# A change to a kernel

A Trainium2 kernel in Tile. Each change is traced through the code before it is run; then its result is given, and at the end why.

## The inputs

From the reference program:

~~~python
kernel_name = 'mk_rec_standalone_d1_rec_5a0562'
def setup_inputs(seed: int = 0):
    np.random.seed(seed)
    _w = jnp.asarray
    def _rec_inputs():
        import jax
        import jax.numpy as jnp
        _rk = jax.random.key(seed)
        r_x = -0.000520686 + 1.00062 * jax.random.normal(jax.random.fold_in(_rk, 1), (1024, 64, 16), jnp.float32)
        return r_x
    r_x = _rec_inputs()
    def _L0_rec_setup():
        import jax, jax.numpy as jnp
        import numpy as np
        B, F, E = (2048, 64, 16)
        CROSS = [128, 128, 128]
        def _cin_forward(x, Ws, bs, fc_w, fc_b, split_half=True):
            x0 = x
            h = x
            xs = []
            n = len(Ws)
            for i in range(n):
                z = jnp.einsum('bfe,bge->bfge', x0, h)
                Bn, f0, fh, e = z.shape
                z = z.reshape(Bn, f0 * fh, e)
                y = jnp.einsum('oc,bce->boe', Ws[i], z) + bs[i][None, :, None]
                if split_half and i != n - 1:
                    half = y.shape[1] // 2
                    x_i, h = (y[:, :half, :], y[:, half:, :])
                else:
                    x_i, h = (y, y)
                xs.append(x_i)
            pooled = jnp.sum(jnp.concatenate(xs, axis=1), axis=2)
            return pooled @ fc_w.T + fc_b
        key = jax.random.key(seed)
        ks = jax.random.split(key, 16)
        x = jax.random.normal(ks[0], (B, F, E), dtype=jnp.float32)
        prev = F
        ws, bs = ([], [])
        fc_in = 0
        for i, out_ch in enumerate(CROSS):
            in_ch = F * prev
            s = 1.0 / np.sqrt(in_ch)
            ws.append(jax.random.uniform(ks[1 + 2 * i], (out_ch, in_ch), jnp.float32, -s, s))
            bs.append(jax.random.uniform(ks[2 + 2 * i], (out_ch,), jnp.float32, -s, s))
            if i != len(CROSS) - 1:
                out_ch //= 2
            prev = out_ch
            fc_in += prev
        sfc = 1.0 / np.sqrt(fc_in)
        fc_w = jax.random.uniform(ks[10], (1, fc_in), jnp.float32, -sfc, sfc)
        fc_b = jax.random.uniform(ks[11], (1,), jnp.float32, -sfc, sfc)
        return {'x': x, 'W0': ws[0], 'b0': bs[0], 'W1': ws[1], 'b1': bs[1], 'W2': ws[2], 'b2': bs[2], 'fc_w': fc_w, 'fc_b': fc_b}
    _L0_rec_all = _L0_rec_setup()
    _L0_rec_in = {k: v for k, v in _L0_rec_all.items() if k in ('W0', 'b0', 'W1', 'b1', 'W2', 'b2', 'fc_w', 'fc_b', )}
    del _L0_rec_all
    return {
        "r_x": r_x,
        "L0_rec_W0": _L0_rec_in["W0"],
        "L0_rec_b0": _L0_rec_in["b0"],
        "L0_rec_W1": _L0_rec_in["W1"],
        "L0_rec_b1": _L0_rec_in["b1"],
        "L0_rec_W2": _L0_rec_in["W2"],
        "L0_rec_b2": _L0_rec_in["b2"],
        "L0_rec_fc_w": _L0_rec_in["fc_w"],
        "L0_rec_fc_b": _L0_rec_in["fc_b"],
    }
~~~

## The kernel

This version passes the check below.

~~~python
from contextlib import ExitStack
import concourse.bass as bass
import concourse.tile as tile
from concourse import mybir
from concourse._compat import with_exitstack
F32 = mybir.dt.float32
AF = mybir.ActivationFunctionType
ALU = mybir.AluOpType
AX = mybir.AxisListType
F = 64
E = 16
B = 1024
CB = 32
N = CB * E
H2 = N // 2
CUT = 24
NCH = B // CB
NI = 4
NJ = 4
NT = NI * NJ
XR = 128 + NI
EXT = 96
HEAD = [2, 3, 0, 1]
NF = len(HEAD)
KEPT = HEAD[-2:]
NV = 260
QS = 16.0
NZ = 14
SPAN = 31
NPAIR = NCH // 2 - 3
GROUPS = [(j, i) for j in range(2) for i in range(NI)]
LATE = 4
FIRST = 7
LAST = 6
ROWS = {**{g: g for g in range(7)}, "plain": 7}
@with_exitstack
def cin_kernel(ctx, tc, xra, xrb, xrd, wh, w0r, w1h, w2t, wx1, wx0, vec, lin, out):
    nc = tc.nc
    ctx.enter_context(tc.manual_schedule())
    const = ctx.enter_context(tc.tile_pool(name="const", bufs=1))
    xp = ctx.enter_context(tc.tile_pool(name="xp", bufs=3))
    sp = ctx.enter_context(tc.tile_pool(name="sp", bufs=2))
    ps = ctx.enter_context(tc.tile_pool(name="ps", bufs=2, space=bass.MemoryType.PSUM))
    dr = ctx.enter_context(tc.tile_pool(name="dr", bufs=1, space=bass.MemoryType.DRAM))
    halves = [slice(0, F), slice(F, 128)]
    turns = {"acc": [0, 1, 2, 3], "set": [4, 5], "y": [6, 7]}
    def bank(name, where, shape=(128, N)):
        if isinstance(where, str):
            n = turns[where].pop(0)
            turns[where].append(n)
        else:
            n = where
        return ps.tile(list(shape), F32, tag=f"bank{n}", name=name, bufs=1)
    def is_turned(k):
        return int(k > 0 and k % 2 == 0)
    def const_tile(name, shape):
        return const.tile(shape, F32, tag=name, name=name)
    blocks = [const_tile(f"z{n}", [128, NI, N]) for n in range(NZ)]
    vacant, left = list(range(NZ)), {}
    def take(uses=1):
        n = vacant.pop(0)
        left[n] = uses
        return n
    def used(n, times=1):
        left[n] -= times
        assert left[n] >= 0
        if left[n] == 0:
            vacant.append(n)
    def flat(n):
        return blocks[n].rearrange("p i n -> p (i n)")
    vs = const_tile("vs", [128, NV])
    fc2, bh1, bh2 = vs[:, 0:1], vs[:, 1:2], vs[0:64, 2:3]
    fcb, fcr = vs[:, 3:4], vs[:, 68:196]
    misc = bank("misc", "acc")
    zeros = nc.const_aps.tensor(0.0, [128, 128])
    for n in (128,) * 5 + (96,):
        nc.tensor.matmul(misc[:, 0:n], zeros, zeros[:, 0:n], start=True, stop=True)
    shift = const_tile("shift", [128, 96])
    nc.gpsimd.memset(shift, 0.0)
    for base in (0, 64, -64):
        nc.gpsimd.affine_select(
            out=shift, in_=shift, compare_op=ALU.not_equal, fill=1.0, base=base,
            pattern=[[-1, 96]], channel_multiplier=1,
        )
    ones = const_tile("ones", [128, 2])
    nc.gpsimd.memset(ones, 0.0)
    nc.gpsimd.memset(ones[0:64, 0:1], 1.0)
    nc.gpsimd.memset(ones[64:128, 1:2], 1.0)
    w_all = const_tile("w_all", [128, NT, 128])
    ws = const_tile("ws", [128, 4, 2 * NI, F])
    v1, v0, dh, dq, dqh = (const_tile(n, [128, F]) for n in ("v1", "v0", "dh", "dq", "dqh"))
    md2 = const_tile("md2", [128, 2, F])
    res = const_tile("res", [128, 128])
    snaps = [const_tile(f"snap{n}", [128, N]) for n in range(4)]
    uu = const_tile("uu", [128, 2, N])
    xas, xbs, xxs, xss, quads = {}, {}, {}, {}, {}
    def load_xa(c, at=slice(0, NI), queues=(nc.sync,)):
        if c not in xas or at.start == 0:
            xas[c] = xp.tile([128, NI, N], F32, tag="xa", name=f"xa_{c}")
        rows = 128 // len(queues)
        for n, queue in enumerate(queues):
            queue.dma_start(
                out=xas[c][rows * n : rows * (n + 1), at, :],
                in_=bass.AP(
                    tensor=xra.tensor, offset=c * XR * N + (at.start + rows * n) * N,
                    ap=[[N, rows], [1, (at.stop - at.start) * N]],
                ),
            )
    def quarter(c, j):
        xbs.setdefault(c, {})[j] = xp.tile([128, N], F32, tag="xb", name=f"xb_{c}_{j}", bufs=9)
        return xbs[c][j]
    def load_xb(c, *js):
        for j in js or range(NJ):
            nc.sync.dma_start(out=quarter(c, j), in_=xrb[c, :, j, :])
    def pair_tile(kept, name, k):
        if k not in kept:
            kept[k] = sp.tile([128, N], F32, tag=name, name=f"{name}_{k}")
        return kept[k]
    def load_xx(k):
        for n in range(2):
            nc.sync.dma_start(out=pair_tile(xxs, "xs", k)[halves[n]], in_=xra[2 * k + n, 0:F])
    def quarter_tile(g, m, tag):
        kept = quads.setdefault(g, {})
        kept[m] = sp.tile([128, N], F32, tag=tag, name=f"quad_{g}_{m}")
        return kept[m]
    def load_quarters(g, *parts, tags=("xx", "d")):
        for m in parts:
            nc.sync.dma_start(out=quarter_tile(g, m, tags[m // 2]), in_=xrd[ROWS[g], m])
    def load_turned(k):
        for n in range(2):
            nc.sync.dma_start(out=pair_tile(xss, "xs", k)[halves[1 - n]], in_=xra[2 * k + n, 0:F])
    def copy_x(c):
        k, x = c // 2, xas[c][:, 0, :]
        nc.scalar.copy(pair_tile(xxs, "xx", k)[halves[c % 2]], x[halves[c % 2]])
    def quad_bank(g, m):
        xbs["quad", g, m] = bank(f"quad_d_{g}_{m}", "y")
        nc.scalar.copy(xbs["quad", g, m], quads[g][m + 1])
    def quad_product(g, m):
        out = quads[g][2 + m // 2]
        nc.vector.tensor_tensor(out, xbs["quad", g, m], quads[g][m], ALU.mult)
    def quad_pair(when, g, m):
        at(when - 2.6, quad_bank, g, m)
        at(when, quad_product, g, m)
    def load_chunk(c):
        load_xa(c)
        load_xb(c)
    c0, c1, c2, c3 = HEAD
    w0b = take()
    w0t = blocks[w0b]
    w2b = [take(), take()]
    w2s = [flat(n) for n in w2b]
    w1b = take()
    w1s = flat(w1b)
    for i in range(NI):
        load_xa(c0, slice(i, i + 1), (nc.sync, nc.scalar) if i == 0 else (nc.sync,))
        nc.sync.dma_start(out=w0t[:, i, :], in_=wh if i == 0 else w0r[:, i - 1, :])
        if i == 0:
            load_xa(c1, slice(0, 1))
    load_xa(c1, slice(1, 4))
    nc.sync.dma_start(out=vs, in_=vec)
    w0s = [w0t[:, i, :].rearrange("p (j v g) -> p j v g", v=2, g=F) for i in range(NI)]
    xb_gps = [quarter("gps", n) for n in range(3)]
    for k in range(2):
        nc.sync.dma_start(out=w2s[k], in_=w2t[k])
    nc.sync.dma_start(out=w1s[:, 0 : 2 * N], in_=w1h[:, 0 : 2 * N])
    load_xa(c2)
    load_xb(c2, 0)
    nc.sync.dma_start(out=w1s[:, 2 * N :], in_=w1h[:, 2 * N :])
    load_xb(c2, 1, 2, 3)
    def shifted(c, j, tag):
        xbs.setdefault(c, {})[j] = bank(f"xp_{c}_{j}", tag)
    def shift_pair(c, js):
        for r, j in enumerate(js):
            for h in range(2):
                at = 4 * j + 3 + 16 * h
                nc.tensor.matmul(
                    xbs[c][j][halves[h]], shift[halves[r], at : at + F],
                    xas[c][halves[r], 0, :], start=True, stop=True,
                )
    w0p = bank("w0p", "set", (128, 2, NJ, F))
    for j, tag in ((1, "y"), (0, "acc"), (2, "set"), (3, "acc")):
        shifted(c0, j, tag)
    shift_pair(c0, (0, 1))
    shift_pair(c0, (2, 3))
    acc = const_tile("acc", [128, 2, NCH // 2, CB])
    hb = const_tile("hb", [128, NF // 2, N])
    accs, zs, ys = {}, {}, {}
    def new_acc(c, n=N, tag="acc"):
        accs[c] = bank(f"acc_{c}", tag, (128, n))
    def product(c, j, first=0, last=NI, engine=nc.vector, uses=1):
        if first == 0:
            zs[c, j] = take(uses)
        at = slice(first, last)
        engine.tensor_tensor(
            blocks[zs[c, j]][:, at, :], xas[c][:, at, :],
            xbs[c][j].unsqueeze(1).to_broadcast([128, last - first, N]), ALU.mult,
        )
    def half_contract(c, *js, last=None):
        for j in js:
            for i in range(NI):
                nc.tensor.matmul(
                    accs[c][halves[i % 2]], w_all[:, j * NI + i, 0:64], blocks[zs[c, j]][:, i, :],
                    start=(j == 0 and i < 2), stop=(j == last and i > 1),
                )
            used(zs[c, j])
    def half_contract_column(c, i, js):
        for j in js:
            for n in range(2):
                nc.tensor.matmul(
                    accs[c][halves[n]], w_all[:, j * NI + i, 0:64],
                    blocks[zs[c, j]][:, i, n * H2 : (n + 1) * H2],
                    start=(i == 0 and j == js[0]), stop=(i == NI - 1 and j == js[-1]),
                )
            if i == NI - 1:
                used(zs[c, j])
    def keep_h1(c):
        if c != c0:
            h, k = halves[c % 2], c // 2
            nc.scalar.activation(hb[h, k, :], accs[c][halves[0]], AF.Identity, bias=bh1[halves[0]])
            nc.scalar.copy(snaps[k][h], accs[c][halves[1]])
            return
        for n in range(2):
            nc.scalar.activation(
                hb[halves[c % 2], c // 2, n * H2 : (n + 1) * H2], accs[c][halves[n]],
                AF.Identity, bias=bh1[halves[n]],
            )
    def head_q_tile(k, j, i):
        t = j * NI + i
        for c in (2 * k, 2 * k + 1):
            nc.tensor.matmul(
                accs[c][halves[1 - c % 2]], w_all[:, t, 64:128], blocks[zs[c, j]][:, i, :],
                start=(t == 0), stop=False, skip_group_check=True,
            )
            used(zs[c, j])
    def factors(c):
        h, acc_c = halves[c % 2], accs[c]
        q = snaps[3][h]
        nc.scalar.activation(
            q, acc_c[64 - h.start : 128 - h.start], AF.Identity, scale=1.0 / QS
        )
        if c in HEAD:
            nc.vector.tensor_tensor(acc_c[h], acc_c[h], hb[h, c // 2, :], ALU.add)
            nc.vector.tensor_tensor(uu[h, 0, :], acc_c[h], q, ALU.mult)
            return
        nc.vector.scalar_tensor_tensor(uu[h, 0, :], acc_c[h], bh1[h], q, ALU.add, ALU.mult)
    def x_v0x(k, to=1):
        nc.vector.scalar_tensor_tensor(
            uu[:, to, :], ys[k], cx, (xss if k > 2 else xxs)[k], ALU.add, ALU.mult
        )
    def sums(k, rows=slice(0, 128), of=slice(0, 2), half=slice(0, CB), at=None):
        nc.vector.tensor_reduce(
            acc[rows, of, k, half],
            uu[rows, of if at is None else at, E * half.start : E * half.stop].rearrange("p k (b e) -> p k b e", e=E),
            AX.X,
            ALU.add,
        )
    def h1_weights(i):
        nc.vector.tensor_tensor(
            w_all[:, i:NT:NI, 0:64], w0s[i][:, :, 0, :], w0p[:, i % 2], ALU.add
        )
    def on_chip(c, j, n):
        nc.scalar.copy(xb_gps[n], xbs[c][j])
        xbs[c][j] = xb_gps[n]
    new_acc(c0, H2)
    shifted(c1, 0, "acc")
    shifted(c1, 3, "y")
    shift_pair(c1, (0, 3))
    nc.scalar.copy(w0p[:, 0], w0s[0][:, :, 1, :])
    h1_weights(0)
    on_chip(c0, 1, 0)
    for i in range(NI):
        for j in (0, 2, 3):
            product(c0, j, i, i + 1)
        product(c0, 1, i, i + 1, engine=nc.gpsimd)
        for n in ((1,), (2, 3), (), ())[i]:
            nc.scalar.copy(w0p[:, n % 2], w0s[n][:, :, 1, :])
            h1_weights(n)
        if i == 0:
            on_chip(c1, 3, 1)
        if i == 2:
            used(w0b)
            for j in (1, 2):
                shifted(c1, j, "y")
            shift_pair(c1, (1, 2))
            on_chip(c1, 2, 2)
        half_contract_column(c0, i, (1, 0, 2, 3) if i else (0, 2, 1, 3))
    new_acc(c1)
    load_xa(c3)
    load_xb(c3, 0, 3, 1, 2)
    fv2 = const_tile("fv2", [128, 32])
    nc.scalar.activation(fv2, fc2.to_broadcast([128, 32]), AF.Identity, scale=QS)
    keep_h1(c0)
    for j in (3, 2):
        product(c1, j, engine=nc.gpsimd)
    product(c1, 0, 0, 2)
    product(c1, 0, 2, 4)
    product(c1, 1)
    v2b = take()
    v2r = flat(v2b)[:, 0:1024].rearrange("p (n c) -> p n c", n=2)
    v2t = res[:, 0:F]
    for n in range(2):
        pv = bank(f"pv2_{n}", ("set", "y")[n])
        for k in range(4):
            nc.tensor.matmul(
                pv[32 * k : 32 * k + 32], fv2, w2s[n][:, k * 512 : (k + 1) * 512],
                start=True, stop=True,
                tile_position=(0, 32 * k),
            )
        nc.vector.transpose(v2r[:, n, :], pv)
        used(w2b[n])
        if n == 0:
            half_contract(c1, 0, 3)
    v2q = v2r.rearrange("p n (s r) -> p (n s) r", r=32)[:, :, 0]
    for h in range(2):
        at = slice(32 * h, 32 * h + 32)
        nc.vector.tensor_copy(v2t[halves[h], at], v2q[halves[h]])
        nc.scalar.copy(v2t[halves[1 - h], at], v2q[halves[h]])
    used(v2b)
    half_contract(c1, 1)
    mb = take()
    m_sb = blocks[mb]
    pms = [
        bank(f"pm_{m}", tag)
        for m, tag in enumerate(("acc", "set", "y", "y"))
    ]
    for m in (0, 1):
        for n in range(2):
            for h in range(2):
                nc.tensor.matmul(
                    pms[m + 2 * n][halves[h ^ n]], v2t[halves[h]],
                    w1s[halves[h], (2 * m + n) * N : (2 * m + n + 1) * N], start=True, stop=True,
                )
    used(w1b)
    cx = const_tile("cx", [128, 1])
    pcx = bank("pcx", "acc", (128, 1))
    for to in halves:
        nc.tensor.matmul(pcx[to], v2t[0:64], bh2, start=True, stop=True)
    half_contract(c1, 2, last=2)
    for m in (0, 2, 1, 3):
        nc.scalar.copy(m_sb[:, m, :], pms[m])
    md = dr.tile([EXT, EXT, F], F32, tag="md", name="md")
    row = EXT * F
    def m_ap(f1, f2, dims):
        return bass.AP(tensor=md.tensor, offset=md.offset + f1 * row + f2 * F, ap=dims)
    m_rows = m_sb.rearrange("p m c -> p (m c)")
    for half, queue in enumerate((nc.sync, nc.scalar)):
        queue.dma_start(
            out=m_ap(0, 32 * half, [[row, F], [1, 32 * F]]), in_=m_rows[halves[half]]
        )
    nc.sync.dma_start(out=m_ap(64, 32, [[row, 32], [1, 32 * F]]), in_=m_rows[64:96])
    nc.sync.dma_start(out=m_ap(32, 64, [[row, 32], [1, 32 * F]]), in_=m_rows[32:64])
    nc.sync.dma_start(out=m_ap(64, 64, [[row, 32], [1, 4 * F]]), in_=m_rows[0:32, 0 : 4 * F])
    nc.sync.dma_start(
        out=m_ap(64, 68, [[row, 4], [4 * F, 7], [1, 4 * F]]),
        in_=m_rows[0:4, 4 * F :].rearrange("p (k c) -> p k c", c=4 * F),
    )
    linear = const_tile("linear", [128, 384])
    nc.sync.dma_start(
        out=linear, in_=bass.AP(tensor=lin.tensor, offset=lin.offset, ap=[[0, 128], [1, 384]])
    )
    used(mb)
    xb2 = bank(f"xp_{c2}_{NJ - 1}", "set")
    nc.scalar.copy(xb2, xbs[c2][NJ - 1])
    xbs[c2][NJ - 1] = xb2
    for j in (0, 1):
        xb3 = bank(f"xp_{c3}_{j}", "y")
        nc.scalar.copy(xb3, xbs[c3][j])
        xbs[c3][j] = xb3
    nc.scalar.activation(cx, pcx, AF.Identity, scale=1.0 / QS)
    keep_h1(c1)
    for c in KEPT:
        copy_x(c)
    new_acc(c2)
    for j in range(NJ):
        product(c2, j, uses=1 + NI)
    product(c3, NJ - 1, engine=nc.gpsimd, uses=1 + NI)
    nc.gpsimd.tensor_tensor(
        ws[:, 0], w_all[:, 8:16, 0:64], w_all[:, 0:8, 0:64], ALU.subtract
    )
    half_contract(c2, *range(NJ), last=3)
    msb = take()
    ms = flat(msb).rearrange("p (v t g) -> p v t g", v=2, g=F)
    nc.gpsimd.memset(ms[halves[0], 1, NI - 1], 0.0)
    def skewed(f1, f2, dims):
        at = len(dims) - 2
        return m_ap(f1, f2, dims[:at] + [[row + F, F]] + dims[at:])
    queues = (nc.sync, nc.scalar)
    def read_columns(j, queue, half):
        n = NI - (j == half == 0)
        queue.dma_start(
            out=ms[halves[half], 1, j * NI : j * NI + n],
            in_=skewed(0, 16 * half + 4 * j + 3, [[row, n], [1, F]]),
        )
    def read_rows(js, queue, half):
        queue.dma_start(
            out=ms[halves[half], 0].rearrange("p (j i) g -> p j (i g)", i=NI)[:, js],
            in_=skewed(
                16 * half + 4 * js.start + 3, 0, [[4 * row, js.stop - js.start], [1, NI * F]]
            ),
        )
    for half, queue in enumerate(queues):
        read_rows(slice(0, 1), queue, half)
        read_columns(0, queue, half)
        read_rows(slice(1, NJ), queue, half)
        for j in range(1, NJ):
            read_columns(j, queue, half)
    new_acc(c3)
    for j in range(NJ - 1):
        product(c3, j, uses=1 + NI)
    keep_h1(c2)
    half_contract(c3, 0, 3, 1, 2, last=2)
    load_xa(4)
    load_xb(4, 3, 0, 1, 2)
    for n, (f1, f2) in enumerate(((0, 32), (32, 0))):
        nc.sync.dma_start(
            out=md2[:, n, :], in_=m_ap(f1, f2, [[0, 4], [row + F, 32], [1, F]])
        )
    def q_weights(j):
        at = slice(j * NI, (j + 1) * NI)
        nc.vector.tensor_tensor(w_all[:, at, 64:128], ms[:, 0, at], ms[:, 1, at], ALU.add)
    keep_h1(c3)
    def add_h1(k, h):
        nc.vector.tensor_tensor(hb[h, k, :], hb[h, k, :], snaps[k][h], ALU.add)
    add_h1(1, halves[1])
    for j in range(2):
        q_weights(j)
    cst = const_tile("cst", [128, 1])
    csl = const_tile("csl", [128, 2])
    turned = const_tile("turned", [128, 2])
    for n in range(2):
        nc.gpsimd.memset(turned[halves[n], n : n + 1], 0.0)
        nc.gpsimd.memset(turned[halves[n], 1 - n : 2 - n], 1.0)
    nc.gpsimd.memset(acc[:, 1, 1, CUT:], 0.0)
    ops = []
    def at(when, fn, *args, **flags):
        ops.append((when, len(ops), fn, args, flags))
    def zipped(when, *columns):
        for n, column in enumerate(columns):
            for m, job in enumerate(column):
                if job is not None:
                    at(when + m + n / len(columns), *job)
    def mm(out, w, rhs, start=False, stop=False):
        nc.tensor.matmul(out, w, rhs, start=start, stop=stop, skip_group_check=True)
    wxs = {}
    def load_wx(v, wx):
        wxs[v] = take()
        nc.sync.dma_start(out=flat(wxs[v]), in_=wx)
    def weigh(v, fc):
        w = flat(wxs[v]).rearrange("p (k c) -> p k c", c=F)
        nc.gpsimd.tensor_tensor(w, w, fc.unsqueeze(1).to_broadcast([128, 32, F]), ALU.mult)
    def add_up(v):
        w = flat(wxs[v]).rearrange("p (k c) -> p k c", c=F)
        nc.vector.tensor_reduce(shift[:, 32 * v : 32 * v + 32], w, AX.X, ALU.add)
        used(wxs[v])
    def place(v, out, scale):
        for m in range(2):
            for h in halves:
                nc.scalar.activation(
                    out[h, 32 * m : 32 * m + 32],
                    shift[halves[m], 32 * v : 32 * v + 32], AF.Identity, scale=scale,
                )
    def turn(to, of):
        for r in range(4):
            nc.scalar.copy(to[32 * r : 32 * r + 32], of[32 * (r ^ 1) : 32 * (r ^ 1) + 32])
    def second(c, j):
        out = bank(f"xp_{c}_{j}", "y")
        nc.scalar.copy(out, xbs[c][j])
        xbs[c][j] = out
    def plain_product(when, c, j):
        at(when - 2.6, second, c, j)
        at(when, product, c, j, uses=NI)
    def new_y(k, where):
        ys[k] = bank(f"y_{k}", where)
    def lane(v, x, outs, far, product, far_outs, far_first=False):
        steps = [
            [(out, v[0], x[0], *rest) for out, *rest in outs],
            [(out, v[1], x[1], cols, False) for out, cols, _ in outs],
            [(out, far, product, *rest) for out, *rest in far_outs],
        ]
        return steps[2:] + steps[:2] if far_first else steps
    def run_lanes(lanes):
        for step in range(3):
            for n in range(2):
                for (row, _), jobs in sorted(lanes.items()):
                    if n >= len(jobs[step]):
                        continue
                    out, w, x, cols, start = jobs[step][n]
                    r = slice(32 * row, 32 * row + 32)
                    mm(out, w[r], x[r, cols], start=start)
    v1s, v0s = ((v, md2[:, n]) for v, n in ((v1, 1), (v0, 0)))
    everything = slice(0, N)
    def plain_bank():
        nc.scalar.copy(ys[0], quads["plain"][1])
    def plain_product_d():
        nc.vector.tensor_tensor(quads["plain"][2], ys[0], quads["plain"][0], ALU.mult)
    def plain_extras():
        xl, xh, d = (quads["plain"][m] for m in range(3))
        lanes = {}
        for row, c in enumerate((0, 1, 4, 5)):
            h, q = c % 2, 1 - c % 2
            lanes[row, q] = lane(
                v1s, (xl, xh), [(accs[c][halves[q]], everything, False)],
                dq, d, [(accs[c][halves[q]], everything, False)], far_first=True,
            )
            lanes[row, h] = lane(
                v0s, (xl, xh), [(ys[c // 2][halves[h]], everything, True)],
                dh, d, [(accs[c][halves[h]], everything, c < 2)],
            )
        run_lanes(lanes)
    def contract(c, j, i, start=False):
        t, z = j * NI + i, blocks[zs[c, j]][:, i, :]
        start = start and t == 0
        for n in range(2):
            m = n ^ (c % 2)
            mm(accs[c][halves[n]], w_all[:, t, 64 * m : 64 * (m + 1)], z, start=start)
        used(zs[c, j])
    def contract_half(c, j, i, n):
        t = j * NI + i
        mm(
            accs[c][halves[n]], w_all[:, t, 64 * (1 - n) : 64 * (2 - n)],
            blocks[zs[c, j]][:, i, :],
        )
        used(zs[c, j], 0.5)
    def contract_all(when, c, start=False):
        for t in range(NT):
            at(when + t, contract, c, t // NI, t % NI, start)
    ROLES = {}
    def pair_bank(p, name):
        if name not in p:
            n = (p["k"] - 3) % 2
            if not ROLES:
                ROLES["even"] = [turns["acc"][m] for m in (0, 1)]
                ROLES["three"] = [*turns["set"], turns["acc"][2]]
                ROLES["odd"] = turns["acc"][3]
            c = (p["k"] - 3) // 2
            if name == "delta":
                where = ROLES["odd"] if n else ROLES["even"][1]
            elif name == "alpha":
                where = ROLES["three"][c % 3] if n else ROLES["even"][0]
            else:
                where = ROLES["three"][(c + 1 + n) % 3]
            p[name] = bank(f"{name}_{p['k']}", where)
        return p[name]
    def alpha(p):
        return pair_bank(p, "alpha")[p["A"]]
    def delta(p):
        return pair_bank(p, "delta")[p["O"]]
    def beta(p):
        return pair_bank(p, "alpha")[p["O"]]
    def gamma(p):
        return pair_bank(p, "gamma")[p["O"]]
    def spare(p):
        return pair_bank(p, "delta")[p["A"]]
    def w_job(p, out, w, t, name, start=False):
        j, i = t // NI % 2, t % NI
        b = p[name][j]
        mm(out(p), w[:, t], blocks[b][:, i, :], start=start)
        used(b)
    FIRST_ROW, SECOND_ROW = GROUPS[:NI], GROUPS[NI:]
    def w_run(p, out, w, name, start=False, at_t=0, order=GROUPS):
        return [
            (w_job, p, out, w, j * NI + i + at_t, name, start and n == 0)
            for n, (j, i) in enumerate(order)
        ]
    def p1_run(p, order, start=True):
        return w_run(p, alpha, wq_all, "X", start, order=order)
    def p7_run(p, order, start=True):
        return w_run(p, delta, s3, "T3", start, order=order)
    wh_all, wq_all = w_all[:, :, 0:64], w_all[:, :, 64:128]
    s1, s2, s3, s4 = (ws[:, n] for n in range(4))
    def w_product(p, c, j, name, uses, engine=nc.vector, of=slice(0, NI)):
        if of.start == 0:
            p.setdefault(name, {})[j % 2] = take(uses)
        engine.tensor_tensor(
            blocks[p[name][j % 2]][:, of], xas[c][:, of],
            xbs[c][j].unsqueeze(1).to_broadcast([128, of.stop - of.start, N]), ALU.mult,
        )
    def w_both(p, j):
        bank = xbs[p["b"]][j + 2]
        nc.vector.tensor_tensor(bank, bank, xbs[p["b"]][j], ALU.add)
        xbs[p["b"]][j] = bank
    def w_mix(p, j, out, in0, in1, first=0, last=NI):
        p.setdefault(out, {})
        if j not in p[out]:
            p[out][j] = p["X"][j] if j and p["k"] > 3 else take(9)
        o, x, y = p[out][j], p[in0][j], p[in1][j]
        if in1 == "B21" and j == p["k"] % 2 ^ 1:
            nc.gpsimd.dma_start(out=blocks[o], in_=blocks[y], accum_op=ALU.add)
            return
        nc.gpsimd.tensor_tensor(
            *(blocks[b][:, first:last] for b in (o, x, y)),
            ALU.subtract if in1 == "T3" else ALU.add,
        )
        if last < NI:
            return
        for b in (x, y):
            if b != o:
                used(b)
    def snap_p1(p):
        nc.scalar.copy(beta(p), alpha(p))
    def snap_u2(p):
        nc.scalar.activation(p["t"][p["O"]], alpha(p), AF.Identity, bias=bh1[p["A"]])
    def snap_p7(p):
        nc.scalar.copy(p["hs"][p["A"]], delta(p))
    def w_hb(p):
        to = p["hs"] if p["late"] else p["t"]
        nc.vector.scalar_tensor_tensor(
            to[p["A"]], alpha(p), bh1[p["A"]], p["hs"][p["A"]], ALU.add, ALU.add
        )
    def w_ha(p):
        rows = p["O"] if p["late"] else slice(0, 128)
        nc.vector.tensor_tensor(p["hs"][rows], p["delta"][rows], p["t"][rows], ALU.add)
    def snap_spare(p):
        nc.scalar.copy(hb[p["A"], 0, :], spare(p))
    def w_qb(p):
        nc.vector.tensor_tensor(alpha(p), alpha(p), hb[p["A"], 0, :], ALU.add)
    def w_uu(p):
        nc.vector.scalar_tensor_tensor(
            uu[:, 0], p["alpha"], 1.0 / QS, p["hs"], ALU.mult, ALU.mult
        )
    def make_pair(t, p, when, mixed):
        a, b = p["a"], p["b"]
        for when, c, j, name, uses in (
            (when[0], b, 2, "B22", 5), (when[1], b, 0, None, 0), (when[2], b, 0, "T3", 9),
            (when[3], a, 0, "X", 5), (when[4], b, 3, "B22", 5), (when[5], b, 1, None, 0),
            (when[6], b, 1, "T3", 9), (when[7], a, 1, "X", 13 if p["k"] > 3 else 5), (when[8], a, 2, "B21", 5),
            (when[9], a, 3, "B21", 5),
        ):
            if name is None:
                at(t + when, w_both, p, j)
                continue
            if name == "B21" and j == 2 and p["k"] == 3:
                at(t + when, w_product, p, c, j, name, uses, engine=nc.gpsimd)
                continue
            if name != "T3":
                ahead = 3.3 if p["k"] > 4 and name == "B22" and j == 2 else 2.7
                if p["k"] == 3 and name == "X" and j == 1:
                    ahead = 10.9
                    at(t + when - ahead, second, c, j)
                    at(t + when - 0.4, w_product, p, c, j, name, uses, of=slice(0, NI // 2))
                    at(t + when + 0.05, w_product, p, c, j, name, uses, of=slice(NI // 2, NI))
                    continue
                at(t + when - ahead, second, c, j)
            at(t + when, w_product, p, c, j, name, uses)
        t2, t1, t4 = ("T2", "X", "T3"), ("T3", "B22", "T2"), ("T2", "T2", "B21")
        for when, j, names in zip(
            mixed, (0, 1, 1, 0, 1, 1, 0), (t2, (*t2, 0, 2), (*t2, 2), t1, t1, t4, t4)
        ):
            if names == t4 and j and p["k"] % 2:
                at(t + when - 1.5, w_mix, p, j, *names, 0, 2)
                names = (*t4, 2)
            at(t + when, w_mix, p, j, *names)
        at(t + 29, lambda: used(p["B21"][p["k"] % 2 ^ 1]))
    def p4_run(p):
        order = SECOND_ROW + FIRST_ROW if p["k"] % 2 else GROUPS
        return w_run(p, delta, wh_all, "T2", at_t=2 * NI, order=order)
    def first_fill(p):
        return p4_run(p)[-LATE : -LATE // 2]
    def second_fill(p):
        return p4_run(p)[-LATE // 2 :]
    def late_run(p, out=alpha, first=0, last=2 * NI):
        return w_run(p, out, s4, "B22", out is gamma)[first:last]
    def pair_lanes(lanes, r, n, tiles):
        xl, xh, da, db = tiles
        y, cols = ys[r["k"]], {"A": r["k"] % 2, "O": 1 - r["k"] % 2}
        b_main, b_other = (spare, alpha) if r["late"] else (alpha, spare)
        for chunk, side, main, other, own, there in (
            ("b", "A", b_main, b_other, 2 * n + 1, 2 * n), ("a", "O", beta, delta, 2 * n, 2 * n + 1),
        ):
            late = r["late"] and chunk == "b"
            lanes[own, cols[side]] = lane(
                v1s, (xl, xh), [(main(r), everything, late)],
                dqh if late else dq, da, [(main(r), everything, False)],
            )
            lanes[there, cols[side]] = lane(
                v0s, (xl, xh), [(y[r[side]], everything, True)],
                dh, db, [(other(r), everything, chunk == "b" and not late)],
            )
    def joint_extras(q, p):
        tiles, lanes = [quads[p["k"] // 2 - 2][m] for m in range(4)], {}
        for n, r in enumerate((q, p)):
            ys[r["k"]] = pair_bank(r, "y")
            pair_lanes(lanes, r, n, tiles)
        run_lanes(lanes)
    def window(t, p, a_column, o_column, p1, p7, u2):
        zipped(t, *(a_column, o_column)[:: -1 if p["k"] % 2 else 1])
        at(t + p1 - 0.4, snap_p1, p)
        at(t + p7 - 0.2, snap_p7, p)
        at(t + u2 - 0.4, snap_u2, p)
    def first_window(t, p, after, left):
        window(
            t, p,
            p1_run(p, GROUPS) + left[1][:2] + w_run(p, alpha, s2, "T2")
            + left[1][2:] + w_run(p, alpha, s1, "T3"),
            p7_run(p, GROUPS) + left[0][:2]
            + w_run(p, beta, wq_all, "B21", False, 2 * NI) + left[0][2:]
            + p1_run(after, FIRST_ROW) + p4_run(p)[:-LATE],
            8, 8, 18,
        )
    def a_leads(t, p, before, after):
        window(
            t, p,
            p1_run(p, SECOND_ROW, False) + first_fill(before) + w_run(p, alpha, s2, "T2")
            + second_fill(before)
            + w_run(p, alpha, s1, "T3") + p7_run(after, FIRST_ROW),
            p7_run(p, GROUPS) + late_run(before) + w_run(p, beta, wq_all, "B21", False, 2 * NI)
            + p4_run(p)[:-LATE],
            4, 8, 14,
        )
        at(t + 15.9, joint_extras, before, p)
        at(t + 24, snap_spare, p)
    def o_leads(t, p, before, after):
        cross = w_run(p, beta, wq_all, "B21", False, 2 * NI)
        lead = late_run(p, gamma, 0, NI) if after is None else p1_run(after, FIRST_ROW)
        window(
            t, p,
            p1_run(p, SECOND_ROW + FIRST_ROW) + first_fill(before) + w_run(p, alpha, s2, "T2")
            + second_fill(before) + w_run(p, alpha, s1, "T3"),
            p7_run(p, SECOND_ROW, False) + late_run(before)
            + cross[:-2] + lead[:2] + cross[-2:] + lead[2:] + p4_run(p)[:-LATE],
            8, 4, 18,
        )
    def end_pair(t, p, whens):
        hb_, ha, uu_, xv, add = whens
        at(t + hb_, w_hb, p)
        at(t + ha, w_ha, p)
        if p["late"]:
            at(t + uu_ - 0.05, w_qb, p)
        at(t + uu_, w_uu, p)
        at(t + xv, x_v0x, p["k"])
        at(t + add, sums, p["k"])
    def load_pair(t, p, b0, a0, b1, a1):
        a, b = p["a"], p["b"]
        at(t + b0, load_xa, b)
        at(t + b0, load_xb, b, 2, 0)
        at(t + a0, load_xa, a)
        at(t + a0, load_xb, a, 0)
        at(t + b1, load_xb, b, 3, 1)
        at(t + a1, load_xb, a, 1, 2, 3)
        early, k = p["k"] > 3, p["k"]
        if k == NCH // 2 - 1:
            at(t + 5, load_quarters, LAST, 3, 2, 1, 0)
            at(t + 1.2, load_turned, k)
            quad_pair(t + 17.5, LAST, 2)
            return
        g = (k - 3) // 2
        if not p["late"]:
            at(t + (25 if early else 11), load_quarters, g, 3, 2, 1, 0)
        at(t + 1.2, load_turned, k)
        quad_pair(t + (6.9 if p["late"] else 31 + 4.5 if early else 27), g, 0 if p["late"] else 2)
    def last_q_weights():
        q_weights(NJ - 1)
        used(msb)
    def w_sums(m):
        h, q = w_all[:, 8 * m : 8 * m + 8, 0:64], w_all[:, 8 * m : 8 * m + 8, 64:128]
        if m:
            nc.gpsimd.tensor_tensor(ws[:, 3], q, ws[:, 1], ALU.subtract)
            nc.gpsimd.tensor_tensor(dq, md2[:, 0, :], md2[:, 1, :], ALU.add)
            nc.gpsimd.tensor_tensor(dh, vs[:, 4:68], vs[:, 196:260], ALU.add)
            nc.gpsimd.tensor_tensor(dqh, dq, dh, ALU.subtract)
            nc.scalar.activation(ws[:, 1], ws[:, 1], AF.Identity, scale=-1.0)
            return
        nc.gpsimd.tensor_tensor(ws[:, 2], h, q, ALU.subtract)
        nc.gpsimd.tensor_tensor(ws[:, 1], ws[:, 0], q, ALU.add)
    for c in KEPT:
        at(-17, new_acc, c, tag="set")
    for m in range(NT):
        at(m - 16, head_q_tile, 0, m // NI, m % NI)
    at(-15, q_weights, 2)
    at(-14, last_q_weights)
    at(-16, w_sums, 0)
    at(-6.9, w_sums, 1)
    for j, when in enumerate((-12.3, -10.5, -6)):
        plain_product(when, 4, j)
    T0 = 33
    at(-7, load_chunk, 5)
    at(-6.7, load_wx, 0, wx0)
    at(-0.1, load_wx, 1, wx1)
    for when, c in ((-7, 4), (1, 5)):
        at(when, copy_x, c)
    for v, fc, mul, add, put in ((0, fcr[:, 0:64], 4, 16.6, 16.65), (1, fcr[:, 64:128], 5, 16.7, 16.75)):
        at(mul, weigh, v, fc)
        at(add, add_up, v)
        at(put, place, v, v1 if v else v0, QS if v else 1.0)
        at(put + 0.01, turn, md2[:, v], v1 if v else v0)
    for j in range(2):
        plain_product(-3 + 2.6 * j, 5, j)
    for when, c, j in ((-12, 4, 3), (-2, 5, 2), (-1, 5, 3)):
        at(when, product, c, j, engine=nc.gpsimd, uses=NI)
    for k in (0, 2):
        at(-0.6, new_y, k, "acc")
        at(27.5, x_v0x, k, k // 2)
        at(27.9, sums, k, slice(0, 128), slice(1, 2), slice(0, CB), slice(k // 2, k // 2 + 1))
    for c in (4, 5):
        at(-0.5, new_acc, c)
    contract_all(0, 4, start=True)
    for t in range(NT - 3):
        at(16 + t, contract, 5, t // NI, t % NI, True)
    at(5.9, load_quarters, "plain", 0, 1, tags=("xs",))
    at(5.9, quarter_tile, "plain", 2, "d")
    at(16, plain_bank)
    at(16.65, plain_product_d)
    at(27.1, plain_extras)
    for c in (0, 1):
        at(34.5, factors, c)
    at(34.6, sums, 0, slice(0, 128), slice(0, 1))
    for c, when in ((4, 15.5), (5, 21.4)):
        at(T0 + when, factors, c)
    at(T0 + 29.1, sums, 2, slice(0, 128), slice(0, 1))
    pairs = [
        {
            "k": k, "A": halves[k % 2], "O": halves[1 - k % 2],
            "b": 2 * k + k % 2, "a": 2 * k + 1 - k % 2,
            "hs": snaps[2 * (k % 2)], "t": snaps[3 - 2 * (k % 2)], "late": k % 2 == 0,
        }
        for k in range(3, 3 + NPAIR)
    ]
    for n, p in enumerate(pairs):
        t = T0 + SPAN * n
        q, after = pairs[n - 1], pairs[n + 1] if n + 1 < NPAIR else None
        if n == 0:
            load_pair(t, p, -39.9, -33.3, -39.8, -27)
            make_pair(
                t, p, (-23.4, -20.7, -20.4, -16.5, -17.2, -16.8, -15.8, -5.2, -13.5, 3),
                (-14, -5.1, -5, 7.2, 12.4, 17.6, 15.9),
            )
            first_window(
                t, p, after, [[(contract_half, 5, 3, i, h) for i in (1, 2, 3)] for h in range(2)]
            )
        else:
            load_pair(t, p, -34, -28, -27.8, -27.7)
            make_pair(
                t, p, (-21.4, -18.7, -18.4, -15.8, -12.2, -9.5, -6.1, -6.2 if n % 2 else -2, 1.6, 4.2),
                (-5, 1.6, 3.6, 7.2 if n % 2 else 0.2, 12.4, 18.6, 18.5 if n % 2 else 16.9),
            )
            (a_leads if n % 2 else o_leads)(t, p, q, after)
            if n % 2:
                end_pair(t, q, (0.7, 21.4, 21.5, 21.3, 36))
            else:
                end_pair(t, q, (0.7, 22.3, 22.4, 9.9, 36))
    NP = NCH // 2
    QP = NP // 4
    res = res.rearrange("p (k b) -> p k b", b=CB)
    outs = out.rearrange("(k h b) o -> h k (b o)", h=2, b=CB)
    po = []
    def pool(k0, k1, part=0, rows=ones, **flags):
        g, at = k0 // QP, slice(k0 % QP, (k1 - 1) % QP + 1)
        nc.tensor.matmul(
            po[0][32 * g : 32 * g + 2, at, :], rows, acc[:, part, k0:k1, :],
            tile_position=(0, 32 * g), skip_group_check=True, **flags,
        )
    def finish(k0, k1, queue):
        g, at = k0 // QP, slice(k0 % QP, (k1 - 1) % QP + 1)
        rows = slice(32 * g, 32 * g + 2)
        nc.scalar.activation(
            res[rows, at, :], po[0][rows, at, :], AF.Identity, bias=cst[rows]
        )
        queue.dma_start(out=outs[:, k0:k1, :], in_=res[rows, at, :])
    def linear_terms():
        for m, factor in enumerate((fcr, linear[:, 256:384])):
            terms = linear[:, 128 * m : 128 * m + 128]
            nc.gpsimd.tensor_tensor(terms, terms, factor, ALU.mult)
    def constants():
        total = csl[:, 0:1]
        nc.vector.tensor_reduce(total, linear[:, 0:256], AX.X, ALU.add)
        nc.scalar.activation(cst, total, AF.Identity, bias=fcb, scale=float(E))
        nc.scalar.activation(csl, cst.to_broadcast([128, 2]), AF.Identity, scale=1.0 / (128 * E))
    at(-15.4, add_h1, 0, slice(0, 128))
    at(-15.8, linear_terms)
    at(-13.8, constants)
    t, q = T0 + SPAN * NPAIR, pairs[-1]
    first, cuts = slice(0, CUT), (slice(0, E * CUT), slice(E * CUT, N))
    ends, hxs = [], []
    def new_ends():
        for n, cols in enumerate(cuts):
            ends.append(
                bank(f"q_{n}", (ROLES["three"][2], ROLES["odd"])[n], (128, cols.stop - cols.start))
            )
    def end_q(c, t, n):
        z = zs[c, t // NI]
        mm(
            ends[n][halves[1 - c % 2]], w_all[:, t, 64:128], blocks[z][:, t % NI, cuts[n]],
            start=(t == 0 and n == 0),
        )
        used(z, 0.5)
    def end_extras():
        hx = bank("hx", "y")
        hxs.append(hx)
        for k, where in ((q["k"], ROLES["three"][0]), (1, "y")):
            new_y(k, where)
        tiles, lanes = [quads[LAST][m] for m in range(4)], {}
        pair_lanes(lanes, q, 0, tiles)
        for c in (2, 3):
            h, o = c % 2, 1 - c % 2
            outs = [(ends[n][halves[o]], cuts[n], n == 1) for n in range(2)]
            lanes[c, o] = lane(
                v1s, tiles[:2], outs,
                dq, tiles[2], [(out, cols, False) for out, cols, _ in outs],
            )
            lanes[c, h] = lane(
                v0s, tiles[:2], [(ys[1][halves[h]], everything, True)],
                dh, tiles[2], [(hx[halves[h]], everything, True)],
            )
        run_lanes(lanes)
    def end_h():
        hx, h = hxs.pop(), hb[:, 1, :]
        nc.vector.tensor_tensor(h, hx, h, ALU.add)
        for n in range(2):
            nc.scalar.copy(snaps[3][halves[1 - n]], h[halves[n]])
    def end_uu(n):
        cols = cuts[n]
        nc.vector.scalar_tensor_tensor(
            uu[:, 0, cols], ends[n], 1.0 / QS, snaps[3][:, cols], ALU.mult, ALU.mult
        )
    def end_gamma():
        at_a = snaps[0][q["A"]]
        nc.scalar.copy(at_a, gamma(q))
        nc.vector.tensor_tensor(alpha(q), alpha(q), at_a, ALU.add)
    def quarters():
        return [(0, 1), (2, QP)] + [(n, n + QP) for n in range(QP, NP, QP)]
    def exchanged():
        return snaps[1][:, 0 : (NP - 3) * CB].rearrange("p (k b) -> p k b", b=CB)
    def exchange():
        for n in range(2):
            nc.scalar.copy(exchanged()[halves[n]], acc[halves[1 - n], 1, 3:NP, :])
    def add_parts():
        for k0, k1 in ((0, 1), (2, 3)):
            done = acc[:, :, k0:k1, :]
            nc.vector.tensor_tensor(done[:, 0], done[:, 0], done[:, 1], ALU.add)
        done = acc[:, 0, 3:NP, :]
        nc.vector.tensor_tensor(done, done, exchanged(), ALU.add)
        po.append(bank("po", ROLES["three"][0], (128, QP, CB)))
    def pools():
        for k in range(0, NP, QP):
            pool(k, k + QP, start=True, stop=k > 0)
        for m in quarters():
            finish(*m, nc.sync)
    for n in (2, 3):
        at(t - 34 + 6 * (n - 2), load_xa, n)
        at(t - 33.5 + 6 * (n - 2), load_xb, n)
    quad_pair(t - 3, LAST, 0)
    at(t - 11.9, load_xx, 1)
    for when, c, j in ((-21.4, 2, 0), (-18.6, 3, 0), (-15.8, 2, 1), (-12.2, 3, 1), (-6.1, 2, 2), (-4.2, 3, 2)):
        plain_product(t + when, c, j)
    for when, c in ((-5, 2), (0, 3)):
        at(t + when, product, c, NJ - 1, engine=nc.gpsimd, uses=NI)
    end_pair(t, q, (0.7, 12.5, 12.9, 9.5, 13.4))
    at(t + 12.2, end_gamma)
    at(t - 0.1, new_ends)
    zipped(
        t,
        [(end_q, 3, m, 0) for m in range(FIRST)] + p4_run(q)[-LATE:]
        + [(end_q, 3, m, 0) for m in range(FIRST, NT)],
        [(end_q, 2, m, 0) for m in range(FIRST)] + late_run(q, first=NI)
        + [(end_q, 2, m, 0) for m in range(FIRST, NT)],
    )
    at(t + 6.9, end_extras)
    at(t + 9.9, end_h)
    at(t + 13.9, exchange)
    at(t + 13.6, x_v0x, 1)
    at(t + 13.7, sums, 1, of=slice(0, 1), at=slice(1, 2))
    t += 23
    at(t - 8, add_parts)
    at(t - 0.2, end_uu, 0)
    at(t - 0.1, sums, 1, of=slice(1, 2), half=first, at=slice(0, 1))
    zipped(
        t,
        *[[(end_q, c, m, 1) for m in range(NT)] for c in (3, 2)]
    )
    at(t + 8, pools)
    for when, n, fn, args, flags in sorted(ops, key=lambda op: op[:2]):
        fn(*args, **flags)
    last = cuts[1]
    end_uu(1)
    pool(1, 2, 1, rows=turned, start=False, stop=True)
    pl = bank("pl", ROLES["three"][1], (2, N - E * CUT))
    nc.tensor.matmul(pl, ones, uu[:, 1, last], start=True, stop=False)
    nc.tensor.matmul(
        pl, csl, nc.const_aps.tensor(1.0, [128, N - E * CUT]), start=False, stop=False
    )
    nc.tensor.matmul(pl, turned, uu[:, 0, last], start=False, stop=True)
    nc.scalar.activation(res[0:2, 1], po[0][0:2, 1], AF.Identity, bias=cst[0:2])
    nc.sync.dma_start(out=outs[:, 1, first], in_=res[0:2, 1, first])
    rl = hb[0:2, 0, 0 : CB - CUT]
    nc.vector.tensor_reduce(rl, pl.rearrange("p (b e) -> p b e", e=E), AX.X, ALU.add)
    nc.sync.dma_start(out=outs[:, 1, CUT:], in_=rl)
def kernel(r_x, L0_rec_W0, L0_rec_b0, L0_rec_W1, L0_rec_b1, L0_rec_W2, L0_rec_b2, L0_rec_fc_w, L0_rec_fc_b):
    import numpy as np
    import concourse.bacc as bacc
    from concourse.bass_utils import run_bass_kernel_spmd as run
    p = np.arange(128)[:, None]
    t = np.arange(NT)[None, :]
    f = (p % F + t % NI) % F
    g = (p % F + 16 * (p // F) + 4 * (t // NI) + 3) % F
    x = np.asarray(r_x).reshape(NCH, CB, F, E).transpose(0, 2, 1, 3).reshape(NCH, F, N)
    xra = x[:, np.arange(XR) % F]
    xrb = x[:, g[:, ::NI]]
    four = 6 + 4 * np.arange(6)[:, None] + np.array([0, 1, 3, 2])
    four = np.concatenate([four, [[30, 31, 2, 3], [0, 1, 4, 5]]])
    xrd = np.stack([
        x.reshape(NCH, 2, 32, N)[four[:, turn], half].reshape(-1, 128, N)
        for turn in ([0, 1, 2, 3], [1, 0, 3, 2]) for half in ([0, 1, 0, 1], [1, 0, 1, 0])
    ], axis=1)
    w0 = np.asarray(L0_rec_W0).reshape(128, F, F)
    w1 = np.asarray(L0_rec_W1).reshape(128, F, F)
    w2 = np.asarray(L0_rec_W2).reshape(128, F, F)
    w0p = np.stack([w0[64:, f, g], w0[64:, g, f]]).transpose(2, 3, 0, 1)
    d = np.arange(F // 2)
    w0p[:F, NI - 1, 1] = 0
    w0p = w0p.reshape(128, NJ, NI, 2 * F).transpose(0, 2, 1, 3).reshape(128, NI, N)
    w1q = w1[64:].reshape(64, 2, 2, 16 * F)
    w1q = np.stack([w1q[:, :, 0], w1q[:, ::-1, 1]], axis=2).transpose(1, 0, 2, 3)
    w1q = w1q.reshape(128, 2, 2, N).transpose(0, 2, 1, 3).reshape(128, 32 * F)
    b0, b1, b2 = (np.asarray(b) for b in (L0_rec_b0, L0_rec_b1, L0_rec_b2))
    fc = np.asarray(L0_rec_fc_w)[0]
    vec = np.concatenate([
        np.stack([
            fc[128:], np.tile(b0[64:], 2), np.tile(b1[64:], 2),
            np.full(128, np.asarray(L0_rec_fc_b)[0]),
        ], axis=1),
        np.tile(w0[64:, d, d + 32].T, (4, 1)),
        np.tile(fc[:128], (128, 1)),
        np.tile(w0[64:, d + 32, d].T, (4, 1)),
    ], axis=1)
    def summed(w):
        return w.reshape(w.shape[0], F, 2, 32).transpose(2, 1, 3, 0).reshape(128, -1)
    ins = {
        "xra": xra,
        "xrb": xrb,
        "xrd": xrd,
        "wh": w0p[:, 0],
        "w0r": w0p[:, 1:],
        "w1h": w1q,
        "w2t": w2.reshape(128, 2, 2, 16, 2, 32).transpose(2, 0, 1, 4, 3, 5).reshape(2, 128, 32 * F),
        "wx1": summed(w1[:64]),
        "wx0": summed(w0[:64]),
        "vec": vec,
        "lin": np.concatenate([b0[:64], b1[:64], b2, fc[128:]]),
    }
    nc = bacc.Bacc("TRN2", target_bir_lowering=False, num_devices=1)
    arrays, args = {}, []
    for name, a in ins.items():
        a = np.ascontiguousarray(a)
        arrays[f"in_{name}"] = a
        args.append(nc.dram_tensor(f"in_{name}", a.shape, mybir.dt.from_np(a.dtype), kind="ExternalInput").ap())
    o = nc.dram_tensor("out_0", (B, 1), F32, kind="ExternalOutput").ap()
    with tile.TileContext(nc) as tc:
        cin_kernel(tc, *args, o)
    r = run(nc, [arrays], core_ids=[0])
    return r.results[0]["out_0"]
~~~

## The check

Each version is built for the chip and then run in the instruction-level simulator with its race detector on. The run must end, and the outputs must be finite and agree with the reference within bounds. A version can fail by a data race, a semaphore race, a deadlock, NaN or inf, wrong values, a read of memory that it has not written, or a refusal by the build. The simulator fills memory that was never written with NaN and refuses most reads of bytes that still belong to an earlier tile. Tile gives a tile its slot at its first write; tiles of one tag take their slots in the order in which the code first writes them, while other ready work may be reordered; a deadlock over slots is found when the kernel is built. The race detector takes semaphore waits and drains, with what follows from them, as order. Queue order serves between TensorE's matmuls and transposes, except in the row-tile case below; on another engine it does not order a compute instruction's write after an earlier compute instruction's read, whatever the distance. It also counts as data races, when nothing orders them, two engines on one PSUM bank and 32-partition quadrant, reads included; two matmuls from different row tiles of one tiling mode into one bank and quadrant; and two Pool instructions in which different Q7 cores both read or both write the same 16 partitions, the cores being counted from each operand's start partition. A wait on an engine's compute instruction covers its earlier compute instructions. Most reads of SBUF or PSUM bytes last written under another tensor's name are refused, padding included.

## Change 1, to the kernel above

~~~diff
--- before.py
+++ after.py
@@ -479,9 +479,10 @@
         ]
         return steps[2:] + steps[:2] if far_first else steps
     def run_lanes(lanes):
+        order = sorted((len(jobs[0]), key, jobs) for key, jobs in lanes.items())
         for step in range(3):
             for n in range(2):
-                for (row, _), jobs in sorted(lanes.items()):
+                for _, (row, _), jobs in order:
                     if n >= len(jobs[step]):
                         continue
                     out, w, x, cols, start = jobs[step][n]
@@ -849,13 +850,6 @@
             po[0][32 * g : 32 * g + 2, at, :], rows, acc[:, part, k0:k1, :],
             tile_position=(0, 32 * g), skip_group_check=True, **flags,
         )
-    def finish(k0, k1, queue):
-        g, at = k0 // QP, slice(k0 % QP, (k1 - 1) % QP + 1)
-        rows = slice(32 * g, 32 * g + 2)
-        nc.scalar.activation(
-            res[rows, at, :], po[0][rows, at, :], AF.Identity, bias=cst[rows]
-        )
-        queue.dma_start(out=outs[:, k0:k1, :], in_=res[rows, at, :])
     def linear_terms():
         for m, factor in enumerate((fcr, linear[:, 256:384])):
             terms = linear[:, 128 * m : 128 * m + 128]
@@ -916,8 +910,6 @@
         at_a = snaps[0][q["A"]]
         nc.scalar.copy(at_a, gamma(q))
         nc.vector.tensor_tensor(alpha(q), alpha(q), at_a, ALU.add)
-    def quarters():
-        return [(0, 1), (2, QP)] + [(n, n + QP) for n in range(QP, NP, QP)]
     def exchanged():
         return snaps[1][:, 0 : (NP - 3) * CB].rearrange("p (k b) -> p k b", b=CB)
     def exchange():
@@ -930,11 +922,6 @@
         done = acc[:, 0, 3:NP, :]
         nc.vector.tensor_tensor(done, done, exchanged(), ALU.add)
         po.append(bank("po", ROLES["three"][0], (128, QP, CB)))
-    def pools():
-        for k in range(0, NP, QP):
-            pool(k, k + QP, start=True, stop=k > 0)
-        for m in quarters():
-            finish(*m, nc.sync)
     for n in (2, 3):
         at(t - 34 + 6 * (n - 2), load_xa, n)
         at(t - 33.5 + 6 * (n - 2), load_xb, n)
@@ -967,23 +954,27 @@
         t,
         *[[(end_q, c, m, 1) for m in range(NT)] for c in (3, 2)]
     )
-    at(t + 8, pools)
     for when, n, fn, args, flags in sorted(ops, key=lambda op: op[:2]):
         fn(*args, **flags)
     last = cuts[1]
     end_uu(1)
+    for k in range(0, NP, QP):
+        pool(k, k + QP, start=True, stop=k > 0)
     pool(1, 2, 1, rows=turned, start=False, stop=True)
+    filled = slice(0, 32 * (NP // QP - 1) + 2)
+    nc.scalar.activation(res[filled], po[0][filled], AF.Identity, bias=cst[filled])
+    for g, queue in ((3, nc.scalar), (1, nc.sync), (2, nc.sync)):
+        queue.dma_start(out=outs[:, QP * g : QP * (g + 1), :], in_=res[32 * g : 32 * g + 2])
     pl = bank("pl", ROLES["three"][1], (2, N - E * CUT))
     nc.tensor.matmul(pl, ones, uu[:, 1, last], start=True, stop=False)
     nc.tensor.matmul(
         pl, csl, nc.const_aps.tensor(1.0, [128, N - E * CUT]), start=False, stop=False
     )
     nc.tensor.matmul(pl, turned, uu[:, 0, last], start=False, stop=True)
-    nc.scalar.activation(res[0:2, 1], po[0][0:2, 1], AF.Identity, bias=cst[0:2])
-    nc.sync.dma_start(out=outs[:, 1, first], in_=res[0:2, 1, first])
-    rl = hb[0:2, 0, 0 : CB - CUT]
-    nc.vector.tensor_reduce(rl, pl.rearrange("p (b e) -> p b e", e=E), AX.X, ALU.add)
-    nc.sync.dma_start(out=outs[:, 1, CUT:], in_=rl)
+    nc.vector.tensor_reduce(
+        res[0:2, 1, CUT:], pl.rearrange("p (b e) -> p b e", e=E), AX.X, ALU.add
+    )
+    nc.sync.dma_start(out=outs[:, 0:QP, :], in_=res[0:2])
 def kernel(r_x, L0_rec_W0, L0_rec_b0, L0_rec_W1, L0_rec_b1, L0_rec_W2, L0_rec_b2, L0_rec_fc_w, L0_rec_fc_b):
     import numpy as np
     import concourse.bacc as bacc
~~~

### Trace

1. The hunks, in order.
- `run_lanes`: lanes are sorted by `(len(jobs[0]), key)` instead of by key. This touches the TensorE order of the lane matmuls into `accs`, `ys`, `hx`, `ends` and the pair banks.
- `finish` is removed: per-group activations `res[rows, at, :] <- po[0][rows, at, :]` and their DMAs.
- `quarters` and `pools` are removed, and so is `at(t + 8, pools)`.
- Tail: the four `pool` calls move behind `end_uu(1)`. One activation covers `res[filled]` and `po[0][filled]`. Three DMAs go out for g = 3, 1, 2.
- Tail end: the reduce of `pl` writes `res[0:2, 1, CUT:]` instead of `hb`, and one DMA writes `outs[:, 0:QP, :]`.

2. The sort itself. Lane keys are unique, so the tuple comparison never reaches `jobs`. The inner `_` is rebound twice per trip and never read. In `plain_extras` every lane has one entry in `jobs[0]`: `far_outs` has length 1 for the `far_first` lanes and `outs` has length 1 for the others. In `joint_extras` both `pair_lanes` calls give length 1 throughout. Both keep the old order exactly.

3. `end_extras`, by hand. q has k = 15, so `late` is False, A = halves[1], O = halves[0], cols = {A: 1, O: 0}.
- Chunk b: (1,1) is v1s into `alpha` with start False. (0,1) is v0s into `y[A]` with start True, and its far step goes into `spare` with start True.
- Chunk a: (0,0) is v1s into `beta`. (1,0) is v0s into `y[O]`, far step into `delta`.
- c = 2: (2,1) has two outs, `ends[0]` and `ends[1]` at halves[1]. (2,0) goes into `ys[1][halves[0]]`, far step into `hx[halves[0]]`.
- c = 3: (3,0) has two outs at halves[0]. (3,1) goes into `ys[1][halves[1]]`, far step into `hx[halves[1]]`.
Old order: (0,0) (0,1) (1,0) (1,1) (2,0) (2,1) (3,0) (3,1). New order: (0,0) (0,1) (1,0) (1,1) (2,0) (3,1) (2,1) (3,0).

4. Does the new order bring two row tiles onto one bank and quadrant? Outputs in step 0, n = 0:
- rows 0 and 1 write the alpha bank at partitions 0-63 (row 0) and 64-127 (row 1), and the y bank at 64-127 (row 0) and 0-63 (row 1);
- `ys[1]` gets 0-63 from row 2 and 64-127 from row 3;
- `ends[0]` gets 64-127 from row 2 and 0-63 from row 3.
Step 2 splits `hx` and the delta bank the same way. Each bank half has one row tile in all three steps, so no such pair arises whatever the order among lanes. Within a lane the order step 0, 1, 2 and n 0, 1 is unchanged. Every `start=True` therefore still precedes the accumulation into its own half, and it clears only the two quadrants it writes. The set of matmuls per bank half is the same as before, and the reorder closes.

5. What does `pool` write? NCH = 32, NP = 16, QP = 4. `po` is `bank("po", ROLES["three"][0], (128, QP, CB))`: 128 fp32 columns, 512 B per partition. With `rows=ones` of shape [128, 2]:
- k = 0: g = 0, `po[0][0:2, 0:4, :]`
- k = 4: g = 1, partitions 32:34
- k = 8: g = 2, partitions 64:66
- k = 12: g = 3, partitions 96:98
`pool(1, 2, 1, rows=turned, start=False, stop=True)` adds into `po[0][0:2, 1:2, :]`. No other line names `po` as an output, and there is no memset of it. Eight partitions of `po` are written in all.

6. The inputs of the moved pools. `acc[:, 0]` is complete after `add_parts` (t − 8 after `t += 23`) and the sums of k = 1 at t + 13.7. `acc[:, 1, 1]` is written by the `sums` over `first` and by `memset(acc[:, 1, 1, CUT:], 0.0)`. All of these are traced before the tail, and Tile draws the waits. The group in quadrant 0 still opens with start at k = 0 and closes with the `turned` pool. Nothing in between clears quadrant 0 of that bank, since the `start=True` pools in between write only quadrants 1, 2 and 3. The accumulation is as before.

7. The new activation. `filled = slice(0, 32 * (16 // 4 - 1) + 2)` = `slice(0, 98)`. The line `nc.scalar.activation(res[filled], po[0][filled], AF.Identity, bias=cst[filled])` reads partitions 0..97, 128 columns each. The operand form is legal: start partition 0, 98 partitions, fp32 from PSUM on ScalarE. `cst` is written on all 128 partitions by `constants`.

Who wrote partitions 2..31, 34..63 and 66..95 of `po`? By step 5, nobody under that name. The Trainium skill, PSUM — Partial Sum Buffer, states that a first matmul clears status bits over the bank and quadrant, not data, and that the unwritten partitions of a quadrant keep their old bytes. The `start=True` pools thus leave those 90 partitions as they were.

8. What do those bytes hold? `end_extras` ran `new_y(q["k"], ROLES["three"][0])`, so `y_15` took the same tag just before `po`. Lanes (0,1) and (1,0) wrote `y[A]` and `y[O]`: all 128 partitions, all N = 512 columns. Columns 0..127 of the 90 partitions were last written under the name `y_15`. `x_v0x` read them at t + 9.5, and the slot then passed to `po`. The data is finite, so no NaN arises from it. The read is of bytes that still belong to an earlier tile, which the simulator refuses. The removed `finish` read only `rows = slice(32 * g, 32 * g + 2)`, and the removed last activation read `po[0][0:2, 1]`. The passing code never touched those partitions, so the exposure is new with `filled`.

9. Remaining places. `res` is one `const_tile` [128, 128], viewed as (128, 4, 32), so writing `res[0:98]` is in bounds. Its earlier use as `v2t` ended long before. The DMAs read `res[96:98]`, `res[32:34]` and `res[64:66]`, shape (2, 4, 32), into `outs[:, 12:16]`, `[:, 4:8]` and `[:, 8:12]`. Together with `outs[:, 0:4]` they name every output once. The stale rows never reach HBM, so the values alone would agree.

10. The last reduce writes `res[0:2, 1, 24:32]`, 8 values per partition from `pl` of (2, 128) viewed as (2, 8, 16). It overwrites what the activation put there, a write after write across ScalarE and VectorE on one tile, which Tile orders. The final DMA of `res[0:2]` waits on both writers. ScalarE reads `po` while TensorE writes `pl`, and these are different banks. The removed blocks carried only Tile-made waits on their own operands, and each surviving reader gets its own.

11. Weighing. The lane reorder closes in step 4, the moved pools in step 6, and the output DMAs in steps 9 and 10. No space grows and no operand rule is broken, so a build refusal is not expected. One fault stands, on every schedule: the activation over `po[0][0:98]` reads 90 partitions that `po` never wrote and that hold the bytes of `y_15`. It is met near the end of the run, before the output DMAs. The forecast is a refused read of another tile's data.

Verdict before the run: it reads memory that it has not written, or goes out of bounds (chance of passing: 5 in 100).

### Result

The version read memory that it had not written, or went out of bounds.

~~~text
RuntimeError: Attempt to read data for psum tensor po_2553 (id: 177) accessed memory that's potentially conflicting with
  - y_15_2488 (line 53, id: 175)
~~~

## Trying a fix

Steps 7 and 8 found this fault: the refused tensor `po_2553` (id 177) is the `po` read through `filled`, and the conflicting `y_15_2488` (id 175, line 53) is the earlier tenant. The repair must write the missing 90 partitions under `po`'s own name.

~~~diff
--- before.py
+++ after.py
@@ -959,6 +959,7 @@
     last = cuts[1]
     end_uu(1)
+    mm(po[0].rearrange("p k b -> p (k b)"), zeros, zeros, start=True)
     for k in range(0, NP, QP):
-        pool(k, k + QP, start=True, stop=k > 0)
+        pool(k, k + QP, start=False, stop=k > 0)
     pool(1, 2, 1, rows=turned, start=False, stop=True)
     filled = slice(0, 32 * (NP // QP - 1) + 2)
~~~

A zero matmul writes all 128 partitions and 128 columns of `po`, so the activation over 98 partitions meets only its bytes. It sets the written bits in every quadrant, and the pools then add onto zero in TensorE queue order, all on full rows. No space grows, and the first writer of `po` remains TensorE. The remaining risk is a later fault in the new output tail, which the refusal would have hidden. Chance of passing: 88 in 100.

The patched version passed the check.

The pass confirms that the zero matmul supplies the missing bytes, and that no later refusal was hidden in the new output tail; the patched version was not run on a chip. The patch cures the fault, because the activation now reads only bytes written under `po`'s name. Writing the 90 partitions was not the only possible repair, as the try's "must" has it: reads as narrow as the pools' writes, as in the passing kernel, also keep to those bytes. It adds one TensorE matmul before the pools and takes `start=True` from them; the single wide activation stays. The two lines were run together, so whether the pools need `start=False` behind the zero matmul is not shown.

## Why change 1 failed

The deciding rule is the check's: most reads of SBUF or PSUM bytes last written under another tensor's name are refused, and this activation's read of `po` is one of them. Before the change, each read of the pools' result was as narrow as the pools' writes, so the gaps did not matter.

By the code, only the checker objects. The Trainium skill, PSUM — Partial Sum Buffer, says unwritten bytes of a cleared region keep their old data and stay readable, and no DMA reads those rows of `res`, so by the code the patch meets the check's rule and changes no output (chip not run).

The trace in hindsight. Steps 7 and 8 decided it, and both hold: the message confirms the earlier tile that step 8 named. The patched version leaves the `run_lanes` order, the three group DMAs and the reduce into `res[0:2, 1, CUT:]` untouched, so the closures of steps 4, 9 and 10 hold in the simulator. Step 6's opening of the quadrant 0 group at k = 0 describes the failing version; in the patched version the zero matmul opens it. Step 9's claim that the failing version's values alone would agree is not run.

To carry over. When several narrow PSUM evacuations are merged into one wide read, list the partitions and columns that are written under the tile's own name, by any engine, and compare them with the new range. A `start=True` matmul clears status bits, not data, so gaps that nothing else has written still hold what the bank held before.
